# A change to a kernel

A Trainium2 kernel in raw Bass. Each change is traced through the code before it is run; then its result is given, and at the end why.

## The inputs

From the reference program:

~~~python
kernel_name = 'mk_decoder_postln_d1_seqx_r8_c2a7f1'
~~~

The reference program's inputs, by name, type and shape:

~~~text
x: float32 [16, 128, 128]
ctx_1024: float32 [16, 128, 128]
mask_1x1xSxS2_fk0: float32 [1, 1, 128, 128]
L0_attn_time_decay: float32 [128]
L0_attn_time_mix_k: float32 [1, 1, 128]
L0_attn_time_mix_v: float32 [1, 1, 128]
L0_attn_time_mix_r: float32 [1, 1, 128]
L0_attn_Wk: float32 [128, 128]
L0_attn_Wv: float32 [128, 128]
L0_attn_Wr: float32 [128, 128]
L0_attn_Wo: float32 [128, 128]
L0_attn_ln_g: float32 [128]
L0_attn_ln_b: float32 [128]
L0_xattn_Wq: float32 [128, 128]
L0_xattn_Wk: float32 [128, 128]
L0_xattn_Wv: float32 [128, 128]
L0_xattn_Wo: float32 [128, 128]
L0_xattn_bo: float32 [128]
L0_ffn_W_exp: float32 [128, 512]
L0_ffn_b_exp: float32 [512]
L0_ffn_up_weights: float32 [9, 256, 2, 2]
L0_ffn_up_bias: float32 [512]
L0_ffn_down_weights: float32 [9, 256, 2, 2]
L0_ffn_W_con: float32 [512, 128]
L0_ffn_b_con: float32 [128]
L0_ffn_down_bias: float32 [128]
~~~

## The kernel

This version passes the check below. Parts that the changes do not touch are left out, as marked.

~~~python
from contextlib import ExitStack
import concourse.bass as bass
from concourse import mybir
FP32 = mybir.dt.float32
BF16 = mybir.dt.bfloat16
ALU = mybir.AluOpType
ACT = mybir.ActivationFunctionType
AX = mybir.AxisListType
def decoder_program(nc, x, ctx_t, mask, mask_t, weights, columns, rows, w_exp_t, w_con,
                    up_local, down_local, up_cross, down_cross, out):
    P = 128
    B = x.shape[0]
    C = x.shape[2]
    T = x.shape[1]
    GB = 4
    G = B // GB
    GT = GB * T
    H = 16
    D = C // H
    HQ = 4
    NQ = H // HQ
    VW = D + 1
    STRIP = 32
    FB = w_exp_t.shape[1]
    LOCAL = 7
    EPS = 1e-5
    DEN_EPS = 1e-8
    MASKED = -1000000000.0
    QK_SCALE = float(D) ** -0.5
    PAIRS = [(0, 0), (0, 1), (0, 2), (1, 0), (1, 1), (2, 0)]
    RUNS = [[(n, p[0], 1) for n, p in enumerate(PAIRS)], [(0, 0, 3), (3, 0, 2), (5, 0, 1)]]
    SHIFT_ROW = len(PAIRS) * D
    NS = 3
    SK = 96
    C_DECAY, C_MIXK, C_MIXV, C_MIXR, C_G, C_B, C_UPB = range(7)
    W_K, W_V, W_R, W_O, X_Q, X_K, X_V, X_O = range(8)
    UP_AT = 3
    DOWN_AT = 8
    HIDDEN_AT = {(10, 1): (0, 0), (10, 3): (0, 1), (11, 1): (0, 2), (11, 3): (0, 3),
                 (14, 3): (1, 0), (15, 1): (1, 1), (15, 3): (1, 2), (16, 1): (1, 3)}
    GELU_AT = {(12, 1): 0, (17, 3): 1}
    OUT_AT = {(13, 1): 0, (13, 3): 1, (18, 1): 2, (18, 3): 3, (19, 1): 4, (19, 3): 5}
    RES_AT = {(13, 2): 0, (14, 0): 1, (18, 2): 2, (19, 0): 3, (19, 2): 4, (20, 0): 5}
    ROWS_AT = {(14, 2): 0, (15, 2): 1, (19, 1): 2, (20, 1): 3, (20, 2): 4, (21, 1): 5}
    NP = B // 2
    PE_QUADS = (3,)
    ctx = ExitStack()
    with ctx:
        def sb(name, shape, dt=FP32):
            return ctx.enter_context(nc.sbuf_tensor(name, shape, dt))
        def sem(name):
            return ctx.enter_context(nc.semaphore(name))
        w_sb = sb("w_sb", [P, 8, C])
        col = sb("col", [P, columns.shape[1]])
        row = sb("row", [P, 3, C])
        row_ffn = sb("row_ffn", [P, C])
        ident = sb("ident", [P, P])
        ident_bf = sb("ident_bf", [P, P], BF16)
        one_col = sb("one_col", [P, 1])
# ... lines 60 to 65 left out
        bias_q = sb("bias_q", [P, T])
        bias_top = sb("bias_top", [P, 1])
        bias_rel = sb("bias_rel", [P, T], BF16)
        bias_k = sb("bias_k", [P, T])
        bias_part = sb("bias_part", [P, 3, T], BF16)
        bias_rest = sb("bias_rest", [P, T])
        x_sb = sb("x_sb", [P, B, C])
        xres = sb("xres", [P, B, C])
        ctx_sb = sb("ctx_sb", [P, 2, GT])
        stats = sb("stats", [P, B, 6])
        mv = sb("mv", [P, B, 2])
        rstd = sb("rstd", [P, 4, B])
        nmr = sb("nmr", [P, 4, B])
        z = sb("z", [P, B, C])
        xn = sb("xn", [P, 2, GB, T + 1])
        hidden = sb("hidden", [P, FB, GT])
        w_cur = sb("w_cur", [P, 3, C])
        w_last = sb("w_last", [P, 3, C])
        ek = sb("ek", [P, 2, GT])
        er = sb("er", [P, 2, GT])
        early = sb("early", [P, 5, GT])
        ekv, den, num, gated = early[:, 0, :], early[:, 1, :], early[:, 2, :], early[:, 3:5, :]
        zt = sb("zt", [P, 2, GT])
        part = [sb(f"part_{s}", [P, 2, 3, GT], BF16) for s in "qk"]
        rest = sb("rest", [P, 2, GT])
        stack = [sb(f"stack_{s}", [P, 2, H, GT], BF16) for s in "qk"]
        v_sb = sb("v_sb", [P, B, H, VW])
        probs = sb("probs", [P, 2, H, T])
        top = sb("top", [P, 2, H])
        top_rest = sb("top_rest", [P, H])
        shift = sb("shift", [P, NS, H], BF16)
        shift_t = sb("shift_t", [NS * H, 2, T], BF16)
        o_t = sb("o_t", [P, NQ, T])
        rden = sb("rden", [P, H])
        o_norm = sb("o_norm", [P, H, D])
# ... lines 101 to 110 left out
        down_cross_m = local_w[:, 1, 0:2 * FB * C].rearrange("p (n f c) -> p n f c", n=2, f=FB)
        up_m = early_flat[:, 2 * GT:3 * GT].rearrange("p (f c) -> p f c", f=FB)
        down_m = early_flat[:, 3 * GT:4 * GT].rearrange("p (f c) -> p f c", f=FB)
        up_b = sb("up_b", [P, FB])
        spill = [nc.dram_tensor(f"spill_{s}", [G, 3, P, GT], BF16, kind="Internal").ap() for s in "qk"]
        bank = [ctx.enter_context(nc.psum_tensor(f"bank{i}", [P, 512], FP32)) for i in range(8)]
# ... lines 117 to 167 left out
        s1_ok = sem("s1_ok")
        max_ok = sem("max_ok")
        shift_ok = sem("shift_ok")
        shiftt_ok = sem("shiftt_ok")
# ... lines 172 to 174 left out
        added_ok = sem("added_ok")
        exp_ok = sem("exp_ok")
        av_ok = sem("av_ok")
        ot_ok = sem("ot_ok")
# ... lines 179 to 202 left out
        h_sb = sem("h_sb")
        gelu_ok = sem("gelu_ok")
        f_ok = sem("f_ok")
        res3_ok = sem("res3_ok")
        stats3_ok = sem("stats3_ok")
        rstd3_ok = sem("rstd3_ok")
        z3_ok = sem("z3_ok")
        out_done = sem("out_done")
        def tok(g):
            return slice(g * GT, (g + 1) * GT)
        def grp(g):
            return slice(g * GB, (g + 1) * GB)
        def pair(n):
            return slice(2 * n, 2 * n + 2)
        def head_tok(s, b, h):
            g, t = divmod(b, GB)
            return stack[s][0:SK, g % 2, h, t * T:(t + 1) * T]
        def bias_on_pe(b, q):
            return q in PE_QUADS
        def added_before(b, q):
            return (NQ - len(PE_QUADS)) * b + sum(not bias_on_pe(b, i) for i in range(q))
        def quads(ap):
            return ap.rearrange("p (h t) -> p h t", h=HQ)
        block = ctx.enter_context(nc.Block())
        @block.sync
        def _(sp):
            def load(dst, src, s):
                sp.dma_start(dst, src).then_inc(s, 16)
            x_tok = x.rearrange("b t c -> t b c")
            load(x_sb[:, grp(0), :], x_tok[:, grp(0), :], x_in[0])
            load(col[:], columns, col_in)
            load(w_sb[:], weights, w_in)
            load(ctx_sb[:, 0, :], ctx_t[:, tok(0)], ctx_in[0])
            load(x_sb[:, grp(1), :], x_tok[:, grp(1), :], x_in[1])
            load(mask_sb[:], mask, mask_in)
            load(mask_t_sb[:], mask_t, mask_in)
# ... lines 239 to 249 left out
            def load_ctx(g):
                sp.wait_ge(kc_ok, g - 1)
                sp.wait_ge(vc_ok, g - 1)
                load(ctx_sb[:, g % 2, :], ctx_t[:, tok(g)], ctx_in[g])
            def spill_parts(s, g):
                sp.wait_ge([q_third, k_third][s], g + 1)
                sp.dma_start(spill[s][g].rearrange("n p t -> p n t"), part[s][:, g % 2, :, :]).then_inc(spilled[s][g], 16)
            def stack_rows(s, g):
                if g >= 2:
                    sp.wait_ge(s2_ok, NQ * GB * (g - 1))
                    if s == 0:
                        sp.dma_start(stack[0][SHIFT_ROW:SHIFT_ROW + NS, g % 2, :, :],
                                     stack[0][SK - NS:SK, g % 2, :, :]).then_inc(stack_zero[g % 2], 16)
                sp.wait_ge(spilled[s][g], 16)
                sp.wait_ge(stack_filled[s], 1)
                for n, first, count in RUNS[s]:
                    sp.dma_start(stack[s][n * D:(n + count) * D, g % 2, :, :],
                                 spill[s][g, first:first + (count if s == 1 else 1)]
                                 .rearrange("n (d h) t -> (n d) h t", d=D)).then_inc(stack_in[s][g % 2], 16)
            def shift_rows(b):
                g, t = divmod(b, GB)
                sp.wait_ge(shiftt_sb, b + 1)
                for n in range(NS):
                    sp.dma_start(stack[0][SHIFT_ROW + n:SHIFT_ROW + n + 1, g % 2, :, t * T:(t + 1) * T],
                                 shift_t[n * H:(n + 1) * H, b % 2, :]).then_inc(shift_in[b % 2], 16)
            def pad_rows(s):
                sp.wait_ge(stack_filled[s], 1)
                sp.dma_start(stack[s][SHIFT_ROW:SK, 1, :, :], stack[s][SHIFT_ROW:SK, 0, :, :]).then_inc(pad_in[s], 16)
# ... lines 278 to 292 left out
            for b in range(1, B):
                if b + 1 < G:
                    spill_parts(0, b + 1)
                shift_rows(b)
                if b % GB == 1 and b >= GB and b // GB + 1 < G:
                    stack_rows(1, b // GB + 1)
                    stack_rows(0, b // GB + 1)
            out_tok = out.rearrange("b t c -> t b c")
            for n in range(NP):
                sp.wait_ge(z3_ok, n + 1)
                sp.dma_start(out_tok[:, pair(n), :], z[:, pair(n), :]).then_inc(out_done, 16)
            sp.wait_ge(out_done, 16 * NP)
        @block.gpsimd
        def _(pool):
            chain = [0]
            def link(ins):
                chain[0] += 1
                ins.then_inc(pool_own, 1)
                pool.wait_ge(pool_own, chain[0])
# ... lines 312 to 321 left out
            def rstd_of(k, bs, last):
                n = bs.stop - bs.start
                r, m = rstd[:, k, bs], nmr[:, k, bs]
                link(nc.gpsimd.tensor_scalar(r, mv[:, bs, 1], EPS, None, ALU.add))
                link(nc.gpsimd.tensor_tensor(r, r, neg_half[:, 0:n], ALU.pow))
                link(nc.gpsimd.tensor_tensor(m, mv[:, bs, 0], r, ALU.mult))
                nc.gpsimd.tensor_scalar(m, m, -1.0, 0.0, ALU.mult, ALU.add).then_inc(last, 1)
            def gate(g):
                pool.wait_ge(num_ok, g + 1)
                if g >= 2:
                    pool.wait_ge(y_ok, g - 1)
                nc.gpsimd.tensor_tensor(gated[:, g % 2, :], num, den, ALU.mult).then_inc(gated_ok, 1)
            def third_part(s, g, rest_s, second, third):
                pool.wait_ge(second, g + 1)
                nc.gpsimd.tensor_tensor(part[s][:, g % 2, 2, :], rest[:, s, :], part[s][:, g % 2, 1, :],
                                        ALU.subtract).then_inc(third, 1)
            def add_row(g, r, done):
                nc.gpsimd.tensor_tensor(xres[:, grp(g), :], z[:, grp(g), :],
                                        r.to_broadcast([P, GB, C]), ALU.add).then_inc(done, 1)
            def stack_fill(s, half):
                two_ones = 1.0 + 0x3F80 * 2.0 ** -23
                nc.gpsimd.memset(stack[s][0:SK, half, :, :].rearrange("p h t -> p (h t)").bitcast(FP32),
                                 two_ones if s == 1 else 0.0).then_inc(stack_filled[s], 1)
            def local_up():
                pool.wait_ge(ffn_in, 96)
                at = 0
                for k in range(LOCAL):
                    n = 2 ** k
                    w = local_w[:, 0, at:at + 2 * n * FB].rearrange("p (f o j) -> p f o j", f=FB, o=2)
                    dst = local_m[0][k % 2][:, 0:2 * n * FB].rearrange("p (f o j) -> p f o j", f=FB, o=2)
                    src = local_m[0][(k + 1) % 2][:, 0:n * FB].rearrange("p (f j) -> p f j", f=FB)
                    for o in range(2):
                        if k == 0:
                            ins = nc.gpsimd.tensor_copy(dst[:, :, o, :], w[:, :, o, :])
                        else:
                            ins = nc.gpsimd.tensor_tensor(dst[:, :, o, :], w[:, :, o, :], src, ALU.mult)
                        if k == LOCAL - 1:
                            ins.then_inc(local_ok, 1)
                        elif o == 1:
                            link(ins)
                        else:
                            link(ins)
                    at += 2 * n * FB
            def local_down():
                at = 0
                for k in range(LOCAL - 1, -1, -1):
                    n = 2 ** (LOCAL - 1 - k)
                    w = local_w[:, 1, at:at + 2 * n * FB].rearrange("p (f i) -> p f i", i=2)
                    dst = local_m[1][k % 2][:, 0:2 * n * FB].rearrange("p (f i) -> p f i", i=2)
                    src = local_m[1][(k + 1) % 2][:, 0:n * FB]
                    for i in range(2):
                        if k == LOCAL - 1:
                            ins = nc.gpsimd.tensor_copy(dst[:, :, i], w[:, :, i])
                        else:
                            ins = nc.gpsimd.tensor_tensor(dst[:, :, i], w[:, :, i], src, ALU.mult)
                        if k == 0:
                            ins.then_inc(local_ok, 1)
                        else:
                            link(ins)
                    at += 2 * n * FB
            for s in range(-1, G + 4):
                if 0 <= s + 1 < G:
# ... lines 384 to 391 left out
                    pool.wait_ge(stats1_ok, s - 1)
                    rstd_of(1, grp(s - 2), rstd1_ok)
                if s == 0:
                    stack_fill(1, 0)
                    stack_fill(0, 0)
                    local_up()
                if 0 <= s - 3 < G:
                    pool.wait_ge(z1_ok, GB * (s - 2))
                    if s == 3:
                        pool.wait_ge(row_in, 48)
                    add_row(s - 3, row[:, 0:1, :], xres1_ok)
            local_down()
            def cross(side, src, stage, dst, last):
                s = 2 ** stage
                n = src.shape[-1]
                other = hidden[:].rearrange("p f t -> p (f t)")[:, 0:FB * n].rearrange("p (f c) -> p f c", f=FB)
                for b in range(FB):
                    bit = (b >> stage) & 1
                    lo, hi = b & ~s, b | s
                    pair = (b >> 1) if stage == 0 else (b & 1)
                    c0 = 8 * stage + 4 * pair + (2 * bit if side == 0 else bit)
                    c1 = c0 + (1 if side == 0 else 2)
                    nc.gpsimd.tensor_scalar(dst[:, b, :], src[:, lo, :], cross_w[:, side, c0:c0 + 1], 0.0,
                                            ALU.mult, ALU.add).then_inc(pool_own, 1)
                    nc.gpsimd.tensor_scalar(other[:, b, :], src[:, hi, :], cross_w[:, side, c1:c1 + 1], 0.0,
                                            ALU.mult, ALU.add).then_inc(pool_own, 1)
                    chain[0] += 2
                pool.wait_ge(pool_own, chain[0])
                ins = nc.gpsimd.tensor_tensor(dst, dst, other, ALU.add)
                if last is not None:
                    ins.then_inc(last, 1)
                    pool.wait_ge(last, 1)
                else:
                    link(ins)
            pool.wait_ge(local_ok, 4)
# ... lines 427 to 434 left out
            for b in range(1, B):
                pool.wait_ge(stats2_ok, b + 1)
                rstd_of(2, slice(b, b + 1), rstd2_ok)
                if b % GB == GB - 1:
                    pool.wait_ge(z2_ok, b + 1)
                    add_row(b // GB, row_ffn[:, None, :], xres2_ok)
                for n in [n for n, (s, q) in enumerate(RES_AT) if s - 5 == b or (b == B - 1 and s - 5 > b)]:
                    pool.wait_ge(stats3_ok, n + 1)
                    rstd_of(3, pair(n), rstd3_ok)
            for n in range(len(RES_AT), NP):
                pool.wait_ge(stats3_ok, n + 1)
                rstd_of(3, pair(n), rstd3_ok)
        @block.vector
        def _(dve):
            chain = [0]
            def link(ins):
                chain[0] += 1
                ins.then_inc(dve_own, 1)
                dve.wait_ge(dve_own, chain[0])
# ... lines 454 to 469 left out
            def scale_weights():
                dve.wait_ge(col_in, 16)
                dve.wait_ge(w_in, 16)
                link(nc.vector.tensor_scalar(one_less[:], col[:, C_MIXK:C_MIXK + 3], -1.0, 1.0, ALU.mult, ALU.add))
                for n in range(3):
                    link(nc.vector.tensor_scalar(w_cur[:, n, :], w_sb[:, n, :], col[:, C_MIXK + n:C_MIXK + n + 1], None,
                                                 ALU.mult))
                    ins = nc.vector.tensor_scalar(w_last[:, n, :], w_sb[:, n, :], one_less[:, n:n + 1], None, ALU.mult)
                    if n < 2:
                        link(ins)
                ins.then_inc(mixw_ok, 1)
            def wkv(g):
# ... lines 482 to 489 left out
                if g >= 1:
                    dve.wait_ge(gated_ok, g)
                nc.vector.tensor_tensor(ekv, ek[:, e, :], bank[2][:], ALU.mult).then_inc(ekv_ok, 1)
                link(nc.vector.tensor_tensor_scan(den, dr, ek[:, e, :], 0.0, ALU.mult, ALU.add))
                dve.wait_ge(ekv_ok, g + 1)
# ... lines 495 to 498 left out
            def split(s, g, psum, scale, first, rest_s, third):
                p, r = part[s][:, g % 2], rest[:, s, :]
                dve.wait_ge(first, g + 1)
                if g >= 1:
                    dve.wait_ge(third, g)
                nc.vector.scalar_tensor_tensor(r, psum, scale, p[:, 0, :], ALU.mult,
                                               ALU.subtract).then_inc(rest_s, 1)
            def residual1(g):
                dve.wait_ge(y_ok, g + 1)
                nc.vector.tensor_tensor(x_sb[:, grp(g), :], x_sb[:, grp(g), :],
                                        bank[4][:].rearrange("p (b c) -> p b c", b=GB), ALU.add).then_inc(res1_ok, 1)
                dve.wait_ge(res1_ok, g + 1)
                norm_stats(x_sb, grp(g), stats1_ok)
            def mixing_step(s):
                if 0 <= s - 4 < G:
                    dve.wait_ge(q_ok, s - 3)
                    split(0, s - 4, bank[6][:], QK_SCALE, q_first, q_rest, q_third)
                if 0 <= s - 1 < G:
                    wkv(s - 1)
                if 0 <= s - 2 < G:
                    residual1(s - 2)
                if 0 <= s + 2 < G:
                    dve.wait_ge(x_in[s + 2], 16)
                    norm_stats(x_sb, grp(s + 2), stats_ok)
                if s == -2:
                    scale_weights()
                if 0 <= s < G:
                    dve.wait_ge(kc_ok, s + 1)
                    split(1, s, bank[7][:], 1.0, k_first, k_rest, k_third)
                if s == 0:
                    dve.wait_ge(mask_in, 32)
                    for m, b in ((mask_sb, bias_q), (mask_t_sb, bias_k)):
                        link(nc.vector.tensor_scalar(m[:], m[:], -1.0, 1.0, ALU.mult, ALU.add))
                        link(nc.vector.tensor_scalar(b[:], m[:], MASKED, None, ALU.mult))
                    link(nc.vector.tensor_reduce(bias_top[:], bias_q[:], AX.X, ALU.max))
                    nc.vector.tensor_scalar(bias_rel[:], bias_q[:], bias_top[:, 0:1], None,
                                            ALU.subtract).then_inc(bias_ok, 1)
                    link(nc.vector.tensor_copy(bias_part[:, 0, :], bias_k[:]))
                    link(nc.vector.tensor_tensor(bias_rest[:], bias_k[:], bias_part[:, 0, :], ALU.subtract))
                    link(nc.vector.tensor_copy(bias_part[:, 1, :], bias_rest[:]))
                    nc.vector.tensor_tensor(bias_part[:, 2, :], bias_rest[:], bias_part[:, 1, :],
                                            ALU.subtract).then_inc(bias_ok, 1)
            def quad_max(b, q):
                dve.wait_ge(s1_ok, NQ * b + q + 1)
                if q == 0 and b >= 2:
                    dve.wait_ge(shift_ok, b - 1)
                nc.vector.tensor_reduce(top[:, b % 2, q * HQ:(q + 1) * HQ], quads(bank[q % 2][:]), AX.X, ALU.max,
                                        negate=True).then_inc(max_ok, 1)
            def shift_parts(b):
                t = top[:, b % 2, :]
                dve.wait_ge(max_ok, NQ * (b + 1))
                if b >= 1:
                    dve.wait_ge(shiftt_ok, b)
# ... lines 552 to 557 left out
            def add_bias(b, q):
                dve.wait_ge(s2_ok, NQ * b + q + 1)
                if b >= 2:
                    dve.wait_ge(av_ok, b - 1)
                nc.vector.tensor_tensor(probs[:, b % 2, q * HQ:(q + 1) * HQ, :], quads(bank[2 + q % 2][:]),
                                        bias_k[:, None, :].to_broadcast([P, HQ, T]), ALU.add).then_inc(added_ok, 1)
            def normalise(b):
                dve.wait_ge(ox_ok, b + 1)
                o = bank[6][:].rearrange("p (h r) -> p h r", r=STRIP)
                nc.vector.reciprocal(rden.rearrange("p (h o) -> p h o", o=1), o[:, :, D:D + 1]).then_inc(rden_ok, 1)
                dve.wait_ge(rden_ok, b + 1)
                if b >= 1:
                    dve.wait_ge(nt_ok, b)
                nc.vector.tensor_tensor(o_norm[:], o[:, :, 0:D],
                                        rden.rearrange("p (h o) -> p h o", o=1).to_broadcast([P, H, D]),
                                        ALU.mult).then_inc(norm_ok, 1)
            def residual2(b):
                dve.wait_ge(op_ok, b + 1)
                if b == 0:
                    dve.wait_ge(xres1_ok, G)
                nc.vector.tensor_tensor(x_sb[:, b, :], xres[:, b, :], bank[6][:, 0:C], ALU.add).then_inc(res2_ok, 1)
                dve.wait_ge(res2_ok, b + 1)
                norm_stats(x_sb, slice(b, b + 1), stats2_ok)
            def residual3(n):
                dve.wait_ge(f_ok, n + 1)
                dve.wait_ge(xres2_ok, n // 2 + 1)
                bs = pair(n)
                nc.vector.tensor_tensor(x_sb[:, bs, :], xres[:, bs, :],
                                        bank[5][:, 0:2 * C].rearrange("p (b c) -> p b c", b=2),
                                        ALU.add).then_inc(res3_ok, 1)
                dve.wait_ge(res3_ok, n + 1)
                norm_stats(x_sb, bs, stats3_ok)
            def output_rows(n):
                dve.wait_ge(rstd3_ok, n + 1)
                dve.wait_ge(t2_ok, 2 * n + 2)
                for b in (2 * n, 2 * n + 1):
                    ins = nc.vector.tensor_scalar(z[:, b, :], x_sb[:, b, :], rstd[:, 3, b:b + 1], nmr[:, 3, b:b + 1],
                                                  ALU.mult, ALU.add)
                    if b == 2 * n:
                        link(ins)
                ins.then_inc(z3_ok, 1)
            def attention_step(s):
                for q in range(NQ):
                    if s < B:
                        quad_max(s, q)
                    if 0 <= s - 2 < B and not bias_on_pe(s - 2, q):
                        add_bias(s - 2, q)
                    if q == 0 and 0 <= s - 5 < B:
                        residual2(s - 5)
                    if q == 1 and 0 <= s - 4 < B:
                        normalise(s - 4)
                    if (s, q) in RES_AT:
                        residual3(RES_AT[s, q])
                    if (s, q) in ROWS_AT:
                        output_rows(ROWS_AT[s, q])
                if s < B:
                    shift_parts(s)
                if s == DOWN_AT:
                    dve.wait_ge(upc_ok, 1)
                    nc.vector.tensor_tensor(up_b[:], up_cross_m[:, 1, :, C], col[:, C_UPB:C_UPB + FB],
                                            ALU.add).then_inc(upb_sb, 1)
            for s in range(-2, G + 1):
                mixing_step(s)
            for s in range(B + 6):
                if s < 3:
                    mixing_step(G + 1 + s)
                attention_step(s)
            for n in range(len(RES_AT), NP):
                residual3(n)
                output_rows(n)
        @block.scalar
        def _(act):
            act.wait_ge(col_in, 16)
            nc.scalar.activation(decay[:], col[:, C_DECAY:C_DECAY + 1], ACT.Exp).then_inc(decay_ok, 1)
            def apply_norm(k, bs, ready, n, done):
                act.wait_ge(ready, n)
                for b in range(bs.start, bs.stop):
                    nc.scalar.activation(z[:, b, :], x_sb[:, b, :], ACT.Identity, bias=nmr[:, k, b:b + 1],
                                         scale=rstd[:, k, b:b + 1]).then_inc(done, 1)
            def second_part(s, g, rest_s, done):
                act.wait_ge(rest_s, g + 1)
                nc.scalar.activation(part[s][:, g % 2, 1, :], rest[:, s, :], ACT.Copy).then_inc(done, 1)
            def mixing_step(s):
                if 0 <= s < G:
                    act.wait_ge(t0_ok, s + 1)
                    if s == 0:
                        act.wait_ge(const_ok, 3)
                    if s >= 2:
                        act.wait_ge(proj_ok, 3 * (s - 1))
                    nc.scalar.activation(xn[:, s % 2, :, 1:T + 1], bank[0][:].rearrange("p (b t) -> p b t", b=GB),
                                         ACT.Identity, bias=col[:, C_B:C_B + 1],
                                         scale=col[:, C_G:C_G + 1]).then_inc(xn_ok, 1)
                if 0 <= s < G:
                    act.wait_ge(vc_ok, s + 1)
                    if s == 0:
                        act.wait_ge(dve_const, 2)
                    nc.scalar.activation(v_sb[:, grp(s), :, 0:D],
                                         bank[5][:].rearrange("p (b h d) -> p b h d", b=GB, h=H),
                                         ACT.Copy).then_inc(v_ok, 1)
                if 0 <= s - 4 < G:
                    second_part(0, s - 4, q_rest, q_second)
                if 0 <= s + 1 < G:
                    apply_norm(0, grp(s + 1), rstd_ok, s + 2, z0_ok)
                if 0 <= s - 3 < G:
                    apply_norm(1, grp(s - 3), rstd1_ok, s - 2, z1_ok)
                if 0 <= s - 1 < G:
                    second_part(1, s - 1, k_rest, k_second)
                if 0 <= s < G:
                    act.wait_ge(proj_ok, 3 * s + 1)
                    if s >= 2:
                        act.wait_ge(gated_ok, s - 1)
                    nc.scalar.activation(ek[:, s % 2, :], bank[1][:], ACT.Exp).then_inc(ek_ok, 1)
                    act.wait_ge(proj_ok, 3 * s + 3)
                    nc.scalar.activation(er[:, s % 2, :], bank[3][:], ACT.Exp, scale=-1.0).then_inc(er_raw, 1)
                if 0 <= s - 3 < G:
                    act.wait_ge(t1_ok, s - 2)
                    nc.scalar.activation(zt[:, (s - 3) % 2, :], bank[5][:], ACT.Copy).then_inc(zt1_ok, 1)
                if 0 <= s < G:
                    act.wait_ge(er_raw, s + 1)
                    nc.scalar.activation(er[:, s % 2, :], er[:, s % 2, :], ACT.Identity,
                                         bias=one_col[:, 0:1]).then_inc(er_ok, 1)
                    act.wait_ge(kc_ok, s + 1)
                    if s >= 2:
                        act.wait_ge(spilled[1][s - 2], 16)
                    nc.scalar.activation(part[1][:, s % 2, 0, :], bank[7][:], ACT.Copy).then_inc(k_first, 1)
                if 0 <= s - 3 < G:
                    g = s - 3
                    act.wait_ge(q_ok, g + 1)
                    if g >= 2:
                        act.wait_ge(spilled[0][g - 2], 16)
                    nc.scalar.activation(part[0][:, g % 2, 0, :], bank[6][:], ACT.Copy,
                                         scale=QK_SCALE).then_inc(q_first, 1)
            def exps(b, q):
                p = probs[:, b % 2, q * HQ:(q + 1) * HQ, :]
                if bias_on_pe(b, q):
                    act.wait_ge(s2_ok, NQ * b + q + 1)
                    if b >= 2:
                        act.wait_ge(av_ok, b - 1)
                    src = quads(bank[2 + q % 2][:])
                else:
                    act.wait_ge(added_ok, added_before(b, q) + 1)
                    src = p
                nc.scalar.activation(p, src, ACT.Exp).then_inc(exp_ok, 1)
            def shift_copy(b):
                act.wait_ge(shiftt_ok, b + 1)
                if b >= 2:
                    act.wait_ge(shift_in[b % 2], 48 * (b // 2))
                nc.scalar.activation(shift_t[:, b % 2, :], bank[7][0:NS * H, 0:T // 2].bitcast(BF16),
                                     ACT.Copy).then_inc(shiftt_sb, 1)
            def copy_out(ready, n, dst, src, done):
                act.wait_ge(ready, n)
                nc.scalar.activation(dst, src, ACT.Copy).then_inc(done, 1)
            def hidden_copy(g, f):
                act.wait_ge(h_ok, FB * g + f + 1)
                if f == 0:
                    act.wait_ge(upb_sb, 1)
                    if g >= 1:
                        act.wait_ge(f_ok, 2 * g)
                nc.scalar.activation(hidden[:, f, :], bank[5][:], ACT.Identity,
                                     bias=up_b[:, f:f + 1]).then_inc(h_sb, 1)
            def gelus(g, t0, t1):
                for f in range(FB):
                    act.wait_ge(h_ok, FB * (g + (t0 > 0)) + f + 1)
                    if f == 0:
                        act.wait_ge(f_ok, 2 * g - 1 if t1 < GT else 2 * g)
                    nc.scalar.activation(hidden[:, f, t0:t1], bank[f][:, t0:t1], ACT.Gelu,
                                         bias=up_b[:, f:f + 1]).then_inc(gelu_ok, 1)
            def attention_step(s):
                for q in range(NQ):
                    if q == 0 and 0 <= s - 4 < B:
                        act.wait_ge(av_ok, s - 3)
                        if s - 4 >= 1:
                            act.wait_ge(ox_ok, s - 4)
                        nc.scalar.activation(o_t[:].rearrange("p g t -> p (g t)"), bank[4][:],
                                             ACT.Copy).then_inc(ot_ok, 1)
                    if q == 1 and 0 <= s - 1 < B:
                        shift_copy(s - 1)
                    if 0 <= s - 2 < B:
                        exps(s - 2, q)
                    if q == 1 and s == UP_AT:
                        act.wait_ge(y_ok, G)
                        copy_out(uplocal_ok, 1, up_rows[:, :, 0:C], bank[5][:].rearrange("p (f c) -> p f c", f=FB),
                                 uplocal_sb)
                    if q == 3 and s == UP_AT:
                        copy_out(uplocal_ok, 2, up_rows[:, :, C], bank[5][:, 0:FB], uplocal_sb)
                    if q == 1 and s == DOWN_AT:
                        copy_out(downm_ok, 1, down_m.rearrange("p f c -> p (f c)"), bank[5][:], downm_sb)
                    if q == 3 and s == DOWN_AT:
                        copy_out(upt_ok, 1, up_m.rearrange("p f c -> p (f c)"), bank[5][:], upm_ok)
                    if q == 2 and 0 <= s - 6 < B:
                        b = s - 6
                        if b >= 2 * GB:
                            act.wait_ge(h_ok, FB * (b // GB - 1))
                        copy_out(t2_ok, b + 1, zt[:, (b // GB) % 2, b % GB * T:(b % GB + 1) * T], bank[7][:, 0:T],
                                 zt2_ok)
                    if q == 3 and 0 <= s - 4 < B:
                        if s - 4 >= 1:
                            act.wait_ge(op_ok, s - 4)
                        copy_out(nt_ok, s - 3, o_norm_t[:], bank[7][:, 0:T], ntsb_ok)
                    if (s, q) in HIDDEN_AT:
                        hidden_copy(*HIDDEN_AT[s, q])
                    if (s, q) in GELU_AT:
                        g = GELU_AT[s, q]
                        act.wait_ge(h_sb, FB * (g + 1))
                        nc.scalar.activation(hidden[:], hidden[:], ACT.Gelu).then_inc(gelu_ok, FB)
                if 0 <= s - 5 < B:
                    apply_norm(2, slice(s - 5, s - 4), rstd2_ok, s - 4, z2_ok)
                if s == B + 2:
                    gelus(2, 0, GT)
                if s == B + 3:
                    gelus(3, 0, GT // 2)
                if s == B + 5:
                    gelus(3, GT // 2, GT)
            for s in range(-1, G + 1):
                mixing_step(s)
            mixing_step(G + 1)
            for s in range(B + 6):
                attention_step(s)
                if s in (1, 2):
                    mixing_step(G + 1 + s)
        @block.tensor
        def _(pe):
            def mm(out_, lhs, rhs, start=True, stop=True, **kw):
                return nc.tensor.matmul(out_, lhs, rhs, start=start, stop=stop, **kw)
            def transposes(dst, g):
                for t in range(GB):
                    ins = nc.tensor.transpose(dst[:, t * T:(t + 1) * T], z[:, g * GB + t, :], ident[:])
                return ins
            def project_in(g):
                pe.wait_ge(z0_ok, GB * (g + 1))
# ... lines 788 to 795 left out
                for t in range(GB):
                    ins = mm(bank[5][:, t * C:(t + 1) * C], ctx_sb[:, g % 2, t * T:(t + 1) * T], w_sb[:, X_V, :])
                ins.then_inc(vc_ok, 1)
                pe.wait_ge(xn_ok, g + 1)
                pe.wait_ge(mixw_ok, 1)
                for n, (free, w) in enumerate(((ek_ok, W_K), (ekv_ok, W_V), (er_raw, W_R))):
                    if g >= 1:
                        pe.wait_ge(free, g)
                    dst = bank[1 + n][:].rearrange("p (b t) -> p b t", b=GB)
                    mm(dst, w_cur[:, w, :], xn[:, g % 2, :, 1:T + 1], stop=False)
                    mm(dst, w_last[:, w, :], xn[:, g % 2, :, 0:T], start=False).then_inc(proj_ok, 1)
            def keys(g):
                if g >= 1:
                    pe.wait_ge(k_rest, g)
                mm(bank[7][:], w_sb[:, X_K, :], ctx_sb[:, g % 2, :]).then_inc(kc_ok, 1)
            def project_out(g):
                pe.wait_ge(gated_ok, g + 1)
                if g >= 1:
                    pe.wait_ge(res1_ok, g)
                for t in range(GB):
                    ins = mm(bank[4][:, t * C:(t + 1) * C], gated[:, g % 2, t * T:(t + 1) * T], w_sb[:, W_O, :])
                ins.then_inc(y_ok, 1)
            def turn_queries(g):
                pe.wait_ge(z1_ok, GB * (g + 1))
                pe.wait_ge(v_ok, min(g + 4, G))
                if g >= 1:
                    pe.wait_ge(zt1_ok, g)
                transposes(bank[5], g).then_inc(t1_ok, 1)
            def project_q(g):
                pe.wait_ge(zt1_ok, g + 1)
                if g >= 1:
                    pe.wait_ge(q_rest, g)
                mm(bank[6][:], w_sb[:, X_Q, :], zt[:, g % 2, :]).then_inc(q_ok, 1)
            up_l = local_m[0][(LOCAL - 1) % 2][:].rearrange("p (f j) -> p f j", f=FB)
            down_l = local_m[1][0][:].rearrange("p (f j) -> p f j", f=FB)
            pe.wait_ge(ident_ok, 2)
            pe.wait_ge(w_in, 16)
            def mixing_step(s):
                if 0 <= s < G:
                    project_in(s)
                if 0 <= s - 3 < G:
                    turn_queries(s - 3)
                if 0 <= s < G:
                    keys(s)
                if 0 <= s - 3 < G:
                    project_q(s - 3)
                if 0 <= s - 1 < G:
                    project_out(s - 1)
            def scores(b, q):
                g = b // GB
                if b % GB == 0 and q == 0:
                    for s in range(2):
                        pe.wait_ge(stack_in[s][g % 2], 16 * len(RUNS[s]) * (g // 2 + 1))
                        if g == 1:
                            pe.wait_ge(pad_in[s], 16)
                    if g >= 2:
                        pe.wait_ge(stack_zero[g % 2], 16 * (g // 2))
                if NQ * b + q >= 2:
                    pe.wait_ge(max_ok, NQ * b + q - 1)
                mm(quads(bank[q % 2][:]), ident_bf[:], bias_rel[:, None, :].to_broadcast([P, HQ, T]), stop=False,
                   skip_group_check=True)
                for j in range(HQ):
                    h = HQ * q + j
                    ins = mm(bank[q % 2][:, j * T:(j + 1) * T], head_tok(0, b, h), head_tok(1, b, h), start=False,
                             stop=(j == HQ - 1), skip_group_check=True)
                ins.then_inc(s1_ok, 1)
            def scores_t(b, q):
                if q == 0:
                    pe.wait_ge(shift_in[b % 2], 48 * (b // 2 + 1))
                n = NQ * b + q - 2
                if n < 0:
                    pe.wait_ge((ekv_ok, er_raw)[q], G)
                elif bias_on_pe(n // NQ, n % NQ):
                    pe.wait_ge(exp_ok, n + 1)
                else:
                    pe.wait_ge(added_ok, added_before(n // NQ, n % NQ) + 1)
                if bias_on_pe(b, q):
                    for i in range(3):
                        mm(quads(bank[2 + q % 2][:]), ident_bf[:], bias_part[:, i, None, :].to_broadcast([P, HQ, T]),
                           start=(i == 0), stop=False, skip_group_check=True)
                for j in range(HQ):
                    h = HQ * q + j
                    if bias_on_pe(b, q):
                        ins = mm(bank[2 + q % 2][:, j * T:(j + 1) * T], head_tok(1, b, h), head_tok(0, b, h),
                                 start=False, stop=(j == HQ - 1), skip_group_check=True)
                    else:
                        ins = mm(bank[2 + q % 2][:, j * T:(j + 1) * T], head_tok(1, b, h), head_tok(0, b, h))
                ins.then_inc(s2_ok, 1)
            def values(b, q):
                pe.wait_ge(exp_ok, NQ * b + q + 1)
                if q == 0 and b == 0:
                    pe.wait_ge(res1_ok, G)
                if q == 0 and b >= 1:
                    pe.wait_ge(ot_ok, b)
                for j in range(HQ):
                    h = HQ * q + j
                    ins = mm(bank[4][STRIP * j:STRIP * j + VW, q * T:(q + 1) * T], v_sb[:, b, h, :],
                             probs[:, b % 2, h, :])
                if q == NQ - 1:
                    ins.then_inc(av_ok, 1)
            def hidden_part(g, f, dst, t0=0, t1=GT):
                pe.wait_ge(zt2_ok, GB * g + t1 // T)
                mm(dst[:, t0:t1], up_m[:, f, :], zt[:, g % 2, t0:t1]).then_inc(h_ok, 1)
            def ffn_out(n):
                pe.wait_ge(gelu_ok, FB * (n // 2 + 1 + (n == NP - 1)))
                if n >= 1:
                    pe.wait_ge(res3_ok, n)
                for t in range(2):
                    at = (n % 2 * 2 + t) * T
                    for f in range(FB):
                        ins = mm(bank[5][:, t * C:(t + 1) * C], hidden[:, f, at:at + T], down_m[:, f, :],
                                 start=(f == 0), stop=(f == FB - 1))
                ins.then_inc(f_ok, 1)
            def beside(s, q):
                if s == UP_AT and q == 1:
                    pe.wait_ge(local_ok, 2)
                    pe.wait_ge(zt1_ok, G)
                    pe.wait_ge(v_ok, G)
                    for f in range(FB):
                        ins = mm(bank[5][:, f * C:(f + 1) * C], up_l[:, f, :], wexp_sb[:, f, 0:C])
                    ins.then_inc(uplocal_ok, 1)
                if s == UP_AT and q == 3:
                    pe.wait_ge(uplocal_sb, 1)
                    for f in range(FB):
                        ins = mm(bank[5][:, f:f + 1], up_l[:, f, :], wexp_sb[:, f, C:C + 1])
                    ins.then_inc(uplocal_ok, 1)
                if s == DOWN_AT and q == 1:
                    pe.wait_ge(uplocal_sb, 2)
                    pe.wait_ge(local_ok, 4)
                    pe.wait_ge(downc_ok, 1)
                    for f in range(FB):
                        ins = mm(bank[5][:, f * C:(f + 1) * C], down_l[:, f, :], down_cross_m[:, 1, f, :])
                    ins.then_inc(downm_ok, 1)
                if s == DOWN_AT and q == 3:
                    pe.wait_ge(downm_sb, 1)
                    pe.wait_ge(upc_ok, 1)
                    for f in range(FB):
                        ins = nc.tensor.transpose(bank[5][:, f * P:(f + 1) * P], up_cross_m[:, 1, f, 0:C], ident[:])
                    ins.then_inc(upt_ok, 1)
                if (s, q) in HIDDEN_AT:
                    g, f = HIDDEN_AT[s, q]
                    if f == 0 and g == 0:
                        pe.wait_ge(upm_ok, 1)
                    elif f == 0:
                        pe.wait_ge(res3_ok, 2 * g)
                    else:
                        pe.wait_ge(h_sb, FB * g + f)
                    hidden_part(g, f, bank[5])
                if (s, q) in OUT_AT:
                    ffn_out(OUT_AT[s, q])
            def attention_step(s):
                for q in range(NQ):
                    if s < B:
                        scores(s, q)
                    if q == 0 and 0 <= s - 5 < B:
                        pe.wait_ge(ntsb_ok, s - 4)
                        pe.wait_ge(norm_ok, s - 4)
                        mm(bank[6][:, 0:C], o_norm_t[:], w_sb[:, X_O, :]).then_inc(op_ok, 1)
                    if q == 1 and 0 <= s - 4 < B:
                        pe.wait_ge(ot_ok, s - 3)
                        if s - 4 == 0:
                            pe.wait_ge(q_rest, G)
                        else:
                            pe.wait_ge(res2_ok, s - 4)
                        for n in range(NQ):
                            ins = nc.tensor.transpose(bank[6][:, n * T:(n + 1) * T], o_t[:, n, :], ident[:])
                        ins.then_inc(ox_ok, 1)
                    if q == 2 and 0 <= s - 6 < B:
                        pe.wait_ge(z2_ok, s - 5)
                        pe.wait_ge(shiftt_sb, min(s, B))
                        pe.wait_ge(ntsb_ok, min(s - 4, B))
                        nc.tensor.transpose(bank[7][:, 0:T], z[:, s - 6, :], ident[:]).then_inc(t2_ok, 1)
                    if 0 <= s - 2 < B:
                        scores_t(s - 2, q)
                    if q == 0 and 0 <= s - 1 < B:
                        pe.wait_ge(shift_ok, s)
                        if s == 1:
                            pe.wait_ge(k_rest, G)
                        if s - 5 >= 0:
                            pe.wait_ge(ntsb_ok, s - 4)
                        nc.tensor.transpose(bank[7][0:NS * H, 0:T // 2].bitcast(BF16),
                                            shift[:].rearrange("p n h -> p (n h)"), ident_bf[:]).then_inc(shiftt_ok, 1)
                    if 0 <= s - 3 < B:
                        values(s - 3, q)
                    if q == 3 and 0 <= s - 4 < B:
                        pe.wait_ge(norm_ok, s - 3)
                        pe.wait_ge(shiftt_sb, min(s, B))
                        if s - 6 >= 0:
                            pe.wait_ge(zt2_ok, s - 5)
                        nc.tensor.transpose(bank[7][:, 0:T], o_norm[:].rearrange("p h d -> p (h d)"),
                                            ident[:]).then_inc(nt_ok, 1)
                    beside(s, q)
                if s == B + 2:
                    pe.wait_ge(max_ok, NQ * B)
                    pe.wait_ge(exp_ok, NQ * B)
                    for f in range(FB):
                        hidden_part(2, f, bank[f])
                if s == B + 3:
                    for f in range(FB):
                        pe.wait_ge(gelu_ok, FB * 2 + f + 1)
                        hidden_part(3, f, bank[f], 0, GT // 2)
                if s == B + 4:
                    ffn_out(NP - 2)
                if s == B + 5:
                    for f in range(FB):
                        pe.wait_ge(gelu_ok, FB * 3 + f + 1)
                        hidden_part(3, f, bank[f], GT // 2, GT)
                    ffn_out(NP - 1)
            for s in range(G + 1):
                mixing_step(s)
            pe.wait_ge(bias_ok, 2)
            pe.wait_ge(dve_const, 2)
            pe.wait_ge(xn_ok, G)
            pe.wait_ge(ek_ok, G)
            for s in range(B + 6):
                attention_step(s)
                if s < 3:
                    mixing_step(G + 1 + s)
def kernel(**inputs):
# ... lines 1015 to 1017 left out
    def f(name):
        return np.asarray(inputs[name])
    P, FB, LOCAL = 128, 4, 7
    x = f("x")
    attn = {n: f("L0_attn_" + n) for n in ("time_decay", "time_mix_k", "time_mix_v", "time_mix_r",
                                           "Wk", "Wv", "Wr", "Wo", "ln_g", "ln_b")}
    def by_dim(w):
        return w.reshape(P, 16, 8).transpose(0, 2, 1).reshape(P, P)
    weights = np.stack([attn["Wk"].T, attn["Wv"].T, attn["Wr"].T, attn["Wo"].T,
                        by_dim(f("L0_xattn_Wq")), by_dim(f("L0_xattn_Wk")), f("L0_xattn_Wv"), f("L0_xattn_Wo")], axis=1)
# ... lines 1028 to 1034 left out
    def up_local(w):
        p, blk = np.arange(P)[:, None, None, None], np.arange(FB)[None, :, None, None]
        parts = []
        for k in range(LOCAL):
            bit, low = np.arange(2)[None, None, :, None], np.arange(2 ** k)[None, None, None, :]
            pair = ((blk * P + p) >> (k + 1) << k) + low
            parts.append(w[k][pair, bit, (p >> k) & 1].reshape(P, -1))
        return np.concatenate(parts, axis=1)
    def down_local(w):
        p, blk = np.arange(P)[:, None, None, None], np.arange(FB)[None, :, None, None]
        parts = []
        for k in range(LOCAL - 1, -1, -1):
            n = 2 ** (LOCAL - 1 - k)
            high, bit = np.arange(n)[None, None, :, None], np.arange(2)[None, None, None, :]
            pair = ((blk * n + high) << k) + (p & (2 ** k - 1))
            parts.append(w[k][pair, (p >> k) & 1, bit].reshape(P, -1))
        return np.concatenate(parts, axis=1)
    def cross(w):
        return np.stack([w[k].reshape(2, P, 2, 2).transpose(1, 0, 2, 3) for k in (LOCAL, LOCAL + 1)],
                        axis=1).reshape(P, 16)
    up, down = f("L0_ffn_up_weights"), f("L0_ffn_down_weights")
# ... lines 1056 to 1063 left out
    for name, a in arrays.items():
        a = np.ascontiguousarray(a)
        given[f"in_{name}"] = a
        args.append(nc.dram_tensor(f"in_{name}", a.shape, mybir.dt.from_np(a.dtype), kind="ExternalInput").ap())
    args.append(nc.dram_tensor("out_y", x.shape, FP32, kind="ExternalOutput").ap())
    decoder_program(nc, *args)
    r = run_bass_kernel_spmd(nc, [given], core_ids=[0])
    return r.results[0]["out_y"]
~~~

## The check

Each version is built for the chip and then run in the instruction-level simulator with its race detector on. The run must end, and the outputs must be finite and agree with the reference within bounds. A version can fail by a data race, a semaphore race, a deadlock, NaN or inf, wrong values, a read of memory that it has not written, or a refusal by the build. The simulator fills memory that was never written with NaN and refuses most reads of bytes that still belong to an earlier tile.

## Change 1, to the kernel above

~~~diff
--- before.py
+++ after.py
@@ -37,10 +37,12 @@
     UP_AT = 3
     DOWN_AT = 8
     HIDDEN_AT = {(10, 1): (0, 0), (10, 3): (0, 1), (11, 1): (0, 2), (11, 3): (0, 3),
-                 (14, 3): (1, 0), (15, 1): (1, 1), (15, 3): (1, 2), (16, 1): (1, 3)}
-    GELU_AT = {(12, 1): 0, (17, 3): 1}
-    OUT_AT = {(13, 1): 0, (13, 3): 1, (18, 1): 2, (18, 3): 3, (19, 1): 4, (19, 3): 5}
-    RES_AT = {(13, 2): 0, (14, 0): 1, (18, 2): 2, (19, 0): 3, (19, 2): 4, (20, 0): 5}
+                 (14, 2): (1, 0), (15, 0): (1, 1), (15, 2): (1, 2), (16, 0): (1, 3)}
+    GELU_AT = {(12, 0): 0, (18, 0): 1}
+    DIRECT_AT = {(17, 3): (2, (0, 1), (0, GT)), (18, 0): (2, (2, 3), (0, GT)), (19, 3): (3, range(FB), (0, GT // 2))}
+    DIRECT_GELU_AT = {(18, 1): (2, (0, GT)), (20, 0): (3, (0, GT // 2))}
+    OUT_AT = {(13, 1): 0, (13, 3): 1, (18, 1): 2, (18, 3): 3, (19, 1): 4, (20, 0): 5, (20, 3): 6}
+    RES_AT = {(13, 2): 0, (14, 0): 1, (18, 2): 2, (19, 0): 3, (19, 2): 4, (20, 1): 5}
     ROWS_AT = {(14, 2): 0, (15, 2): 1, (19, 1): 2, (20, 1): 3, (20, 2): 4, (21, 1): 5}
     NP = B // 2
     PE_QUADS = (3,)
@@ -78,11 +80,11 @@
         nmr = sb("nmr", [P, 4, B])
         z = sb("z", [P, B, C])
         xn = sb("xn", [P, 2, GB, T + 1])
-        hidden = sb("hidden", [P, FB, GT])
+        exps_kr = sb("exps_kr", [P, 4, GT])
+        ek, er = exps_kr[:, 0:2, :], exps_kr[:, 2:4, :]
+        hidden = [sb("hidden", [P, FB, GT]), exps_kr]
         w_cur = sb("w_cur", [P, 3, C])
         w_last = sb("w_last", [P, 3, C])
-        ek = sb("ek", [P, 2, GT])
-        er = sb("er", [P, 2, GT])
         early = sb("early", [P, 5, GT])
         ekv, den, num, gated = early[:, 0, :], early[:, 1, :], early[:, 2, :], early[:, 3:5, :]
         zt = sb("zt", [P, 2, GT])
@@ -220,7 +222,7 @@
         def bias_on_pe(b, q):
             return q in PE_QUADS
         def added_before(b, q):
-            return (NQ - len(PE_QUADS)) * b + sum(not bias_on_pe(b, i) for i in range(q))
+            return sum(not bias_on_pe(*divmod(n, NQ)) for n in range(NQ * b + q))
         def quads(ap):
             return ap.rearrange("p (h t) -> p h t", h=HQ)
         block = ctx.enter_context(nc.Block())
@@ -404,7 +406,7 @@
             def cross(side, src, stage, dst, last):
                 s = 2 ** stage
                 n = src.shape[-1]
-                other = hidden[:].rearrange("p f t -> p (f t)")[:, 0:FB * n].rearrange("p (f c) -> p f c", f=FB)
+                other = hidden[0][:].rearrange("p f t -> p (f t)")[:, 0:FB * n].rearrange("p (f c) -> p f c", f=FB)
                 for b in range(FB):
                     bit = (b >> stage) & 1
                     lo, hi = b & ~s, b | s
@@ -604,7 +606,7 @@
                         add_bias(s - 2, q)
                     if q == 0 and 0 <= s - 5 < B:
                         residual2(s - 5)
-                    if q == 1 and 0 <= s - 4 < B:
+                    if q == 2 and 0 <= s - 4 < B:
                         normalise(s - 4)
                     if (s, q) in RES_AT:
                         residual3(RES_AT[s, q])
@@ -711,16 +713,15 @@
                 act.wait_ge(h_ok, FB * g + f + 1)
                 if f == 0:
                     act.wait_ge(upb_sb, 1)
-                    if g >= 1:
-                        act.wait_ge(f_ok, 2 * g)
-                nc.scalar.activation(hidden[:, f, :], bank[5][:], ACT.Identity,
+                nc.scalar.activation(hidden[g][:, f, :], bank[5][:], ACT.Identity,
                                      bias=up_b[:, f:f + 1]).then_inc(h_sb, 1)
-            def gelus(g, t0, t1):
+            def gelus(g, tokens):
+                t0, t1 = tokens
                 for f in range(FB):
                     act.wait_ge(h_ok, FB * (g + (t0 > 0)) + f + 1)
                     if f == 0:
-                        act.wait_ge(f_ok, 2 * g - 1 if t1 < GT else 2 * g)
-                    nc.scalar.activation(hidden[:, f, t0:t1], bank[f][:, t0:t1], ACT.Gelu,
+                        act.wait_ge(f_ok, 2 * (g - 2) + t1 * 2 // GT)
+                    nc.scalar.activation(hidden[g % 2][:, f, t0:t1], bank[f][:, t0:t1], ACT.Gelu,
                                          bias=up_b[:, f:f + 1]).then_inc(gelu_ok, 1)
             def attention_step(s):
                 for q in range(NQ):
@@ -759,15 +760,13 @@
                     if (s, q) in GELU_AT:
                         g = GELU_AT[s, q]
                         act.wait_ge(h_sb, FB * (g + 1))
-                        nc.scalar.activation(hidden[:], hidden[:], ACT.Gelu).then_inc(gelu_ok, FB)
+                        nc.scalar.activation(hidden[g][:], hidden[g][:], ACT.Gelu).then_inc(gelu_ok, FB)
+                    if (s, q) in DIRECT_GELU_AT:
+                        gelus(*DIRECT_GELU_AT[s, q])
                 if 0 <= s - 5 < B:
                     apply_norm(2, slice(s - 5, s - 4), rstd2_ok, s - 4, z2_ok)
-                if s == B + 2:
-                    gelus(2, 0, GT)
-                if s == B + 3:
-                    gelus(3, 0, GT // 2)
                 if s == B + 5:
-                    gelus(3, GT // 2, GT)
+                    gelus(3, (GT // 2, GT))
             for s in range(-1, G + 1):
                 mixing_step(s)
             mixing_step(G + 1)
@@ -903,7 +902,7 @@
                 for t in range(2):
                     at = (n % 2 * 2 + t) * T
                     for f in range(FB):
-                        ins = mm(bank[5][:, t * C:(t + 1) * C], hidden[:, f, at:at + T], down_m[:, f, :],
+                        ins = mm(bank[5][:, t * C:(t + 1) * C], hidden[n // 2 % 2][:, f, at:at + T], down_m[:, f, :],
                                  start=(f == 0), stop=(f == FB - 1))
                 ins.then_inc(f_ok, 1)
             def beside(s, q):
@@ -941,6 +940,14 @@
                     else:
                         pe.wait_ge(h_sb, FB * g + f)
                     hidden_part(g, f, bank[5])
+                if (s, q) in DIRECT_AT:
+                    g, blocks, (t0, t1) = DIRECT_AT[s, q]
+                    for f in blocks:
+                        if g == 2:
+                            pe.wait_ge((max_ok, exp_ok)[f // 2], NQ * B)
+                        else:
+                            pe.wait_ge(gelu_ok, FB * 2 + f + 1)
+                        hidden_part(g, f, bank[f], t0, t1)
                 if (s, q) in OUT_AT:
                     ffn_out(OUT_AT[s, q])
             def attention_step(s):
@@ -985,17 +992,6 @@
                         nc.tensor.transpose(bank[7][:, 0:T], o_norm[:].rearrange("p h d -> p (h d)"),
                                             ident[:]).then_inc(nt_ok, 1)
                     beside(s, q)
-                if s == B + 2:
-                    pe.wait_ge(max_ok, NQ * B)
-                    pe.wait_ge(exp_ok, NQ * B)
-                    for f in range(FB):
-                        hidden_part(2, f, bank[f])
-                if s == B + 3:
-                    for f in range(FB):
-                        pe.wait_ge(gelu_ok, FB * 2 + f + 1)
-                        hidden_part(3, f, bank[f], 0, GT // 2)
-                if s == B + 4:
-                    ffn_out(NP - 2)
                 if s == B + 5:
                     for f in range(FB):
                         pe.wait_ge(gelu_ok, FB * 3 + f + 1)
~~~

### Trace

1. Hunks in order.
- Tables: group 1 hidden parts go to (14,2), (15,0), (15,2), (16,0). Gelus go to (12,0) and (18,0). `DIRECT_AT` and `DIRECT_GELU_AT` are new. OUT 5 goes to (20,0), OUT 6 is added at (20,3), and RES 5 goes to (20,1).
- Buffers: `exps_kr` [P,4,GT] holds `ek`, `er` and hidden group parity 1.
- `added_before` is rewritten.
- `cross` scratch is now `hidden[0]`.
- DVE `normalise` moves from q 1 to q 2 (bank 6, `norm_ok`).
- `hidden_copy` loses its `f_ok` wait. `gelus` takes a tuple and a new `f_ok` count.
- ACT gelu calls move into the q loop.
- `ffn_out` reads `hidden[n // 2 % 2]`.
- PE gains the DIRECT branch (banks 0 to 3) and loses the blocks at B+2, B+3 and B+4.

2. Sizes. The bank shape gives GT=512 and T=128. FB=4, and the reference to group 3 with pair NP-1 fits G=4, B=16, NP=8, so s runs 0 to 21. Space: before, 8 KiB + 4 + 4 per partition; after, 8 + 8. Nothing grows. `ek[:, e, :]` is a slice of a slice, the same form as `gated` over `early`.

3. `added_before(b,q)`: with PE quad 3 it counts 3 per full b plus q for q up to 3. At (2,1) it gives 7, and the old formula gives 3*2+1=7. Equal.

4. Can `hidden[1]` overwrite live `ek`/`er`? The first write is `hidden_copy(1,0)` at ACT (14,2). The printed last readers are DVE's `ekv` product and the scan of wkv(3). The scan is under `link` and the product under `dve.wait_ge(ekv_ok, g + 1)`. Other readers are in wkv's left-out lines, whose product `num_ok` gates `gate`. `gated_ok` 4 leads to PE `y_ok` 4, and ACT ran `act.wait_ge(y_ok, G)` at s=3. The `upb_sb` wait, raised by DVE at s=8, comes after that as well. Ordered.

5. Is the removed `f_ok` wait in `hidden_copy` needed? Group 0 lives in `hidden[0]` and group 1 in `hidden[1]`, so ffn_out(0) and ffn_out(1) read other bytes. The bank 5 hazard is on PE: at (14,2) it waits `res3_ok` 2, raised by DVE residual3(1) at (14,0) after f_ok 2. Parts 1 to 3 wait `h_sb` 5, 6, 7, each from the previous ACT copy. zt2 needed at (14,2) is 4+4=8, which is b=7, copied at ACT (13,2). Closed.

6. The count of `h_ok`: group 0 to 4, group 1 to 8 at (16,0), blocks 0 and 1 of group 2 to 10 at (17,3), blocks 2 and 3 to 12 at (18,0), group 3 first half to 16 at (19,3), second half to 20 at s=21. `gelus` waits 9..12, then 13..16, then 4*(3+1)+f+1=17..20. These match. The zt refill for b=12 waits `h_ok` 8, so group 1's reads of slot 1 are complete.

7. Banks 0 to 3 at the new places. At (17,3), blocks 0 and 1 wait `max_ok` 64: the last quad_max, (15,3), has read bank 1, and (15,2) before it bank 0. At (18,0), blocks 2 and 3 wait `exp_ok` 64, reached at ACT (17,3). Each DVE read of banks 2 and 3 came before an exp through `added_ok`. The zt count of 12 is b=11, copied at ACT (17,2); PE's transpose for it precedes (17,3). At (19,3) part f waits `gelu_ok` 9+f, so ACT has finished reading bank f; zt2 needs 12+2=14, b=13, copied at (19,2). At s=21, part f waits 13+f, the end of the first-half gelu on that bank. No two engines meet in a bank.

8. The count of `gelu_ok`: 4 at (12,0), 8 at (18,0), 12 at (18,1), 16 at (20,0), 20 at the end of 21. `ffn_out` waits 4,4,8,8,12,12,16 and FB*5=20. Could gelus(2) finish before the group 1 gelu and mislead n=2? All are on ACT, issued in order, and the Trainium skill's PSUM page calls the ScalarE queue strict FIFO; the count 8 is not reached by any other mix.

9. Overwrites of the hidden halves. gelus(2) waits f_ok 0+512*2//512=2: ffn_out(0) and (1) have read `hidden[0]`. gelus(3,(0,256)) waits 2+1=3: ffn_out(2) has read columns 0..255 of `hidden[1]`, while ffn_out(3) reads 256..511, disjoint. gelus(3,(256,512)) waits 4. Reads: n=4,5 use index 0 and n=6,7 use index 1, with `at` 0,128 or 256,384. The right group each time.

10. `normalise` at q 2. For b=s-4 it waits `ox_ok` b+1 from PE (s,1). The next bank 6 write is the PE output product at (s+1,0), which waits `norm_ok` s-3, this very increment. PE (s,3) also waits it. Does anything on PE before (s,2)'s work wait for it? PE (s,2) waits `z2_ok` s-5, `shiftt_sb` and `ntsb_ok` s-4, all from earlier steps or ACT (s,1). No circle.

11. Late chain for deadlock. PE (17,3) needs ACT (17,2). PE (18,0) needs exp 64. ACT (18,0) gelu needs `h_sb` 8 from (16,0). ACT (18,1) needs h_ok 12. PE ffn_out(2) at (18,1) needs gelu 8 and res3 2. DVE residual3(2) at (18,2) follows normalise(14), whose transposes precede ffn_out(2). PE (18,3) needs res3 3. DVE (19,0) gives 4, and PE (19,1) ffn_out(4) gives f_ok 5, after the transposes that normalise(15) awaits. DVE (19,2) gives res3 5, and PE (20,0) ffn_out(5) gives f_ok 6. DVE (20,1) residual3(5) gives res3 6, and PE (20,3) ffn_out(6) has gelu 16 from ACT (20,0). That gelu needs h_ok 16 from PE (19,3), which needs gelu 12. It runs through.

12. Pool follows `RES_AT`: b=8:0, 9:1, 13:2, 14:3 and 4, 15:5, then 6 and 7. At b=15 it first waits `z2_ok` 16, from ACT's end of step 20. ACT step 20 needs t2 15 from PE (20,2), whose z2_ok 15 came at the end of step 19. DVE (20,2) needs rstd3 5, from b=14; DVE (21,1) needs rstd3 6, after b=15. residual3(6) waits f_ok 7 and xres2 4, both available by then; ffn_out(7) waits res3 7. No loop closes.

13. Are the removed PE blocks covered? B+2's `max_ok` and `exp_ok` waits, B+3's `gelu_ok` and B+4's ffn_out(6) all reappear. `len(RES_AT)` remains 6, so the tails do pairs 6 and 7 once. `OUT_AT` gives 0..6, with 7 at B+5: each once.

14. `cross` scratch in `hidden[0]`: the up cross is behind `upb_sb`, and the down cross behind PE's `downc_ok` wait at (8,1), before any `h_ok`. ACT's first copy waits both.

15. Weighing: no fault was found. The riskiest new access is gelus(3, first half) into `hidden[1]`, closed by `act.wait_ge(f_ok, 2 * (g - 2) + t1 * 2 // GT)`; next is the reuse of `ek`/`er`, closed by the `y_ok` wait together with wkv's partly unseen lines. The forecast is a pass.

Verdict before the run: it passes the check (chance of passing: 88 in 100).

### Result

The version passed the check.

## Why change 1 passed

A near version deadlocked:

~~~text
DeadlockException: Deadlock detected!
simulate(): machine quiescent with 22 timeline(s) still parked — deadlock:
  core 0 I-1536: parked on SemWait { wait: SyncWait { sync_type: semaphore, id: 187, ant_name: Some("ox_ok"), wait_mode: sem_ge_imm, wait_value: Some(16), wait_reg: None }, receive_overhead_ns: 7 }
  core 0 I-2130: parked on SemWait { wait: SyncWait { sync_type: semaphore, id: 213, ant_name: Some("f_ok"), wait_mode: sem_ge_imm, wait_value: Some(4), wait_reg: None }, receive_overhead_ns: 8 }
[cut]
~~~

From that version to this one (the hunks that bear on the fault; 5 others are left out):

~~~diff
--- before.py
+++ after.py
@@ -38,9 +38,11 @@
     DOWN_AT = 8
     HIDDEN_AT = {(10, 1): (0, 0), (10, 3): (0, 1), (11, 1): (0, 2), (11, 3): (0, 3),
-                 (14, 3): (1, 0), (15, 1): (1, 1), (15, 3): (1, 2), (16, 1): (1, 3)}
-    GELU_AT = {(12, 1): 0, (18, 1): 1}
-    OUT_AT = {(13, 1): 0, (13, 3): 1, (18, 3): 2, (19, 1): 3, (19, 3): 4, (20, 1): 5}
-    RES_AT = {(13, 2): 0, (14, 0): 1, (19, 0): 2, (19, 2): 3, (20, 0): 4, (20, 2): 5}
-    ROWS_AT = {(14, 2): 0, (15, 2): 1, (20, 1): 2, (20, 3): 3, (21, 1): 4, (21, 2): 5}
+                 (14, 2): (1, 0), (15, 0): (1, 1), (15, 2): (1, 2), (16, 0): (1, 3)}
+    GELU_AT = {(12, 0): 0, (18, 0): 1}
+    DIRECT_AT = {(17, 3): (2, (0, 1), (0, GT)), (18, 0): (2, (2, 3), (0, GT)), (19, 3): (3, range(FB), (0, GT // 2))}
+    DIRECT_GELU_AT = {(18, 1): (2, (0, GT)), (20, 0): (3, (0, GT // 2))}
+    OUT_AT = {(13, 1): 0, (13, 3): 1, (18, 1): 2, (18, 3): 3, (19, 1): 4, (20, 0): 5, (20, 3): 6}
+    RES_AT = {(13, 2): 0, (14, 0): 1, (18, 2): 2, (19, 0): 3, (19, 2): 4, (20, 1): 5}
+    ROWS_AT = {(14, 2): 0, (15, 2): 1, (19, 1): 2, (20, 1): 3, (20, 2): 4, (21, 1): 5}
     NP = B // 2
     PE_QUADS = (3,)
@@ -79,9 +81,9 @@
         z = sb("z", [P, B, C])
         xn = sb("xn", [P, 2, GB, T + 1])
-        hidden = sb("hidden", [P, FB, GT])
+        exps_kr = sb("exps_kr", [P, 4, GT])
+        ek, er = exps_kr[:, 0:2, :], exps_kr[:, 2:4, :]
+        hidden = [sb("hidden", [P, FB, GT]), exps_kr]
         w_cur = sb("w_cur", [P, 3, C])
         w_last = sb("w_last", [P, 3, C])
-        ek = sb("ek", [P, 2, GT])
-        er = sb("er", [P, 2, GT])
         early = sb("early", [P, 5, GT])
         ekv, den, num, gated = early[:, 0, :], early[:, 1, :], early[:, 2, :], early[:, 3:5, :]
@@ -712,14 +714,13 @@
                 if f == 0:
                     act.wait_ge(upb_sb, 1)
-                    if g >= 1:
-                        act.wait_ge(f_ok, 2 * g)
-                nc.scalar.activation(hidden[:, f, :], bank[5][:], ACT.Identity,
+                nc.scalar.activation(hidden[g][:, f, :], bank[5][:], ACT.Identity,
                                      bias=up_b[:, f:f + 1]).then_inc(h_sb, 1)
-            def gelus(g, t0, t1):
+            def gelus(g, tokens):
+                t0, t1 = tokens
                 for f in range(FB):
                     act.wait_ge(h_ok, FB * (g + (t0 > 0)) + f + 1)
                     if f == 0:
-                        act.wait_ge(f_ok, 2 * g - 1 if t1 < GT else 2 * g)
-                    nc.scalar.activation(hidden[:, f, t0:t1], bank[f][:, t0:t1], ACT.Gelu,
+                        act.wait_ge(f_ok, 2 * (g - 2) + t1 * 2 // GT)
+                    nc.scalar.activation(hidden[g % 2][:, f, t0:t1], bank[f][:, t0:t1], ACT.Gelu,
                                          bias=up_b[:, f:f + 1]).then_inc(gelu_ok, 1)
             def attention_step(s):
@@ -760,13 +761,11 @@
                         g = GELU_AT[s, q]
                         act.wait_ge(h_sb, FB * (g + 1))
-                        nc.scalar.activation(hidden[:], hidden[:], ACT.Gelu).then_inc(gelu_ok, FB)
+                        nc.scalar.activation(hidden[g][:], hidden[g][:], ACT.Gelu).then_inc(gelu_ok, FB)
+                    if (s, q) in DIRECT_GELU_AT:
+                        gelus(*DIRECT_GELU_AT[s, q])
                 if 0 <= s - 5 < B:
                     apply_norm(2, slice(s - 5, s - 4), rstd2_ok, s - 4, z2_ok)
-                if s == B + 2:
-                    gelus(2, 0, GT)
-                if s == B + 3:
-                    gelus(3, 0, GT // 2)
                 if s == B + 5:
-                    gelus(3, GT // 2, GT)
+                    gelus(3, (GT // 2, GT))
             for s in range(-1, G + 1):
                 mixing_step(s)
@@ -904,5 +903,5 @@
                     at = (n % 2 * 2 + t) * T
                     for f in range(FB):
-                        ins = mm(bank[5][:, t * C:(t + 1) * C], hidden[:, f, at:at + T], down_m[:, f, :],
+                        ins = mm(bank[5][:, t * C:(t + 1) * C], hidden[n // 2 % 2][:, f, at:at + T], down_m[:, f, :],
                                  start=(f == 0), stop=(f == FB - 1))
                 ins.then_inc(f_ok, 1)
~~~

The riskiest place is ACT's wait on `f_ok` before it overwrites `hidden`, because PE needs later ACT work to raise `f_ok`.

In the near version ACT runs `gelus(2, 0, GT)` at the end of step 18 and waits for `f_ok` 4. That is `ffn_out(3)`, which its `OUT_AT` puts at (19,1). On PE the `o_t` transposes come first there, behind `pe.wait_ge(ot_ok, s - 3)`, which is 16. ACT raises `ot_ok` to 16 only at (19,0), behind its own parked wait. DVE reaches `normalise(15)` and parks on `ox_ok` 16. The message names both parked waits; the `ot_ok` link follows from the code.

Now `hidden` has two buffers, and `act.wait_ge(f_ok, 2 * (g - 2) + t1 * 2 // GT)` asks 2 for group 2, met at (13,3). Group 3 asks 3 and 4, from PE (18,1) and (18,3), both before (19,1). The old kernel also asked 4, but had `ffn_out(3)` at (18,3), so it was protected by its table.

The deciding rule comes from the code: each engine's stream passes its waits in program order, so no increment may sit behind a wait that needs it. Whether the edit of the buffers and counts alone would cure the near version is not run.

The trace in hindsight. The forecast was right. Step 9 decided it, with counts 2, 3 and 4 and the buffer index; step 11 adds that PE (18,3) runs `ffn_out(3)`. Step 11 leaves out the `ot_ok` 16 edge from ACT (19,0) to PE (19,1), the very link on which the near version hung; the new counts satisfy it. 

Step 4 rested on left-out lines of `wkv` for the readers of `er` and for `num_ok`, and step 14 on the unseen increments of `upc_ok` and `downc_ok`. The simulator pass settles those for the simulator; a chip run is not run.

To carry over. When a buffer-reuse wait or the table that schedules its producer moves, check that the producer's increment does not stand behind an instruction that needs later work of the waiting engine, here `ot_ok` from ACT before `ffn_out` on PE.
